# A change to a kernel

A Trainium2 kernel in raw Bass. Each change is traced through the code before it is run; then its result is given, and at the end why.

## The inputs

From the reference program:

~~~python
kernel_name = 'mk_metaformer_d2_conv_nhwc384_r4_db607d'
~~~

The reference program's inputs, by name, type and shape:

~~~text
x: float32 [16, 16, 16, 96]
L0_conv_qkv_w: float32 [288, 96]
L0_conv_qkv_b: float32 [288]
L0_conv_proj_w: float32 [96, 96]
L0_conv_proj_b: float32 [96]
L0_conv_logit_scale: float32 [12, 1, 1]
L0_conv_cpb_w1: float32 [128, 2]
L0_conv_cpb_b1: float32 [128]
L0_conv_cpb_w2: float32 [12, 128]
L0_ffn_W1: float32 [384, 96]
L0_ffn_b1: float32 [384]
L0_ffn_W2: float32 [96, 384]
L0_ffn_b2: float32 [96]
L1_conv_w_q: float32 [96, 96]
L1_conv_b_q: float32 [96]
L1_conv_w_off0: float32 [3, 3, 16, 96]
L1_conv_b_off0: float32 [96]
L1_conv_ln_g: float32 [96]
L1_conv_ln_b: float32 [96]
L1_conv_w_offp: float32 [16, 2]
L1_conv_w_k: float32 [96, 96]
L1_conv_b_k: float32 [96]
L1_conv_w_v: float32 [96, 96]
L1_conv_b_v: float32 [96]
L1_conv_w_o: float32 [96, 96]
L1_conv_b_o: float32 [96]
L1_ffn_gate_w: float32 [96, 4]
L1_ffn_gate_b: float32 [4]
L1_ffn_w1: float32 [4, 96, 384]
L1_ffn_b1: float32 [4, 384]
L1_ffn_w2: float32 [4, 384, 96]
L1_ffn_b2: float32 [4, 96]
~~~

## The kernel

This version passes the check below. Parts that the changes do not touch are left out, as marked.

~~~python
from contextlib import ExitStack
import concourse.bass as bass
from concourse import mybir
F32 = mybir.dt.float32
BF16 = mybir.dt.bfloat16
I32 = mybir.dt.int32
ALU = mybir.AluOpType
ACT = mybir.ActivationFunctionType
AX = mybir.AxisListType
RMAX = bass.bass_isa.ReduceOp.max
P = 128
IMAGES = 16
SIDE = 16
TOK = SIDE * SIDE
TILES = TOK // P
C = 96
HEADS = 12
HD = C // HEADS
PAIRS = HEADS // 2
SLOT = 64
SPLIT = 6 * HD
MASKROWS = 5
MAXCOL = SPLIT + MASKROWS
FULL = MAXCOL + 3
WIN = 64
# ... lines 26 to 33 left out
DG = 6
GC = C // DG
# ... lines 36 to 48 stand in the diff
        def sb(name, shape, dt=F32):
            return ctx.enter_context(nc.sbuf_tensor(name, shape, dt))
        ident = sb("ident", [P, P])
# ... lines 52 to 76 left out
        wkv = sb("wkv", [P, 2 * C])
        wo = sb("wo", [P, C])
        wg = sb("wg", [P, EXPERTS])
# ... lines 80 to 113 left out
        xraw = sb("xraw", [P, TILES, C])
        xin = sb("xin", [P, TILES, C])
        xres = sb("xres", [P, TILES, C])
# ... lines 117 to 119 left out
        b_xn = sb("b_xn", [P, TILES, C])
        f_xnt = sb("f_xnt", [P, TOK])
        b_xnt = sb("b_xnt", [P, TOK])
        xst = sb("xst", [P, TOK])
# ... lines 124 to 133 left out
        va = sb("va", [P, TILES, HEADS, 32])
        nm = sb("nm", [P, TILES, 2, PAIRS])
        nmr = sb("nmr", [P, TILES, 2, PAIRS])
        prob = sb("prob", [P, 4, 2, TOK])
        ot = sb("ot", [P, 3, TOK])
        rec = sb("rec", [P, TILES, HEADS])
        on = sb("on", [P, TILES, C])
        ont = sb("ont", [P, TOK])
        hb = sb("hb", [P, 3, MT, TOK])
        ycl = sb("ycl", [C, TOK])
        qpad = sb("qpad", [P, 3, SIDE + 2, SIDE])
        tn = sb("tn", [P, TILES, C])
        tnt = sb("tnt", [P, TOK])
        th = sb("th", [C, 2, TOK])
        hat = sb("hat", [C, 2, TOK])
        xz = sb("xz", [P, TILES, DG // 2, 2, 2 * GC])
# ... lines 150 to 155 stand in the diff
        eq = sb("eq", [P, TILES, EXPERTS, EXPERTS])
        acc = sb("acc", [P, TILES, C])
        ps = ctx.enter_context(nc.psum_tensor("ps", [P, 8, 512], F32))
        def bank_bf(b):
# ... lines 160 to 170 stand in the diff
            def __init__(self, name, n):
                self.sem = ctx.enter_context(nc.semaphore(name))
# ... lines 173 to 176 left out
        def signals(prefix, owner, **counts):
            for k, n in counts.items():
                made[prefix + k] = (Signal(prefix + k, n), owner)
        def plain_sem(name):
            return ctx.enter_context(nc.semaphore(name))
        weights_in = plain_sem("weights_in")
        bt_dma = plain_sem("bt_dma")
        bias_dma = plain_sem("bias_dma")
        setup_dve = plain_sem("setup_dve")
        setup_pool = plain_sem("setup_pool")
        setup_pe = plain_sem("setup_pe")
        setup_act = plain_sem("setup_act")
        gam = [plain_sem(f"gamma{n}") for n in range(2)]
        gam_all = [plain_sem(f"gamma_all{n}") for n in range(2)]
        gam_ready = [plain_sem(f"gamma_ready{n}") for n in range(2)]
        own_sems = {k: plain_sem(k) for k in ("dve_first", "dve_mid", "dve_last", "dve_sample", "pool_split")}
        signals("a_", "sp", x_in=48, x1_out=48)
        signals("a_", "dve", var=1, xn=1, qk=2, nm=2, prob=2, on=2, x1=1, var2=1, xn2=1, gm=1)
        signals("a_", "pool", rstd=1, va=1, split=1, rstd2=1)
        signals("a_", "act", xnt=1, sq=2, qkv_sb=2, v=1, copies=1, qt_sb=2, kt_sb=2, q2t_sb=2, exp=2, ot=1, ont=1,
                x2t_sb=1, y1_sb=1)
        signals("a_", "pe", xt=1, qkv=2, qt=2, kt=2, s=2, q2t=2, st=2, pv=1, otr=2, ontp=1, proj=1,
                x2t=1, y1=1)
# ... lines 200 to 212 stand in the diff
        def waits(eng, prefix, i):
            def w(name, k):
                sig = made[prefix + name][0]
                eng.wait_ge(sig.sem, sig.at(i, k))
            return w
# ... lines 218 to 221 left out
        settled = {k: plain_sem("settled_" + k) for k in ("sp", "pool", "pe")}
        def settle(eng, who):
            eng.sem_inc(settled[who], 1)
# ... lines 225 to 230 left out
        def run_pass(eng, order, behind, **parts):
            last = max(behind.values())
            def turn(j, there):
                turn_of(order, {c: p(j - behind[c]) for c, p in parts.items() if there(behind[c])})
            for j in range(1, last + 1):
                turn(j, lambda n: n < j)
            with eng.Fori(last + 1, IMAGES + 1) as j:
                turn(j, lambda n: True)
            for j in range(IMAGES + 1, IMAGES + last + 1):
                turn(j, lambda n: j - n <= IMAGES)
        def kept(i, k=0):
            return slots(i)[:, TILES * C * k:TILES * C * (k + 1)].rearrange("p (t c) -> p t c", c=C)
        def queries_keys(i):
            return slots(i)[:, TILES * C:3 * TILES * C].rearrange("p (n c) -> p n c", c=HD)
        def slots(i):
            return y1all[:, bass.ds(i - 1, 1)].rearrange("p a m n -> p (a m n)")
        class Own:
            def __init__(self, eng, sem):
                self.eng, self.sem, self.n = eng, own_sems[sem], 0
                eng.sem_clear(self.sem)
            def mark(self, ins):
                ins.then_inc(self.sem, 1)
                self.n += 1
                return self.n
            def wait(self, n):
                self.eng.wait_ge(self.sem, n)
            def link(self, ins):
                self.wait(self.mark(ins))
# ... lines 259 to 264 left out
        def _(sp):
            prime(sp, "sp")
            for t, name in loads:
                sp.dma_start(t[:], A[name]).then_inc(weights_in, 16)
            sp.wait_ge(setup_act, 2)
            sp.dma_start(bt_dram, bt_sb[:, :]).then_inc(bt_dma, 16)
            sp.wait_ge(bt_dma, 16)
            for rj in range(8):
                src = bass.AP(bt_dram.tensor, bt_dram.offset + rj * 15, [[1, 8], [REL, HEADS], [1, 7 * 15 + 8]])
                sp.dma_start(ebraw[rj * 8:rj * 8 + 8, :, 0:7 * 15 + 8], src).then_inc(bt_dma, 16)
            sp.wait_ge(setup_dve, DSETUP)
            sp.wait_ge(setup_pool, PZERO)
            for k in range(3):
                for t in range(TILES):
                    sp.dma_start(bias3[k:k + 1, :, t, :], bpart[:, k, 0:EXPERTS * C].rearrange("p (h n) -> p h n", h=2)).then_inc(bias_dma, 16)
                sp.dma_start(cbias3[k:k + 1, :], bpart[:, k, EXPERTS * C:]).then_inc(bias_dma, 16)
            cut = TOK - SHIFT * SIDE - P
            def shifted(i):
                base = (i - 1) * TOK
# ... lines 284 to 286 left out
            def project_a(i):
                w = waits(sp, "a_", i)
                w("xn", 0)
                settle(sp, "sp")
                for rows_, t, part in shifted(i):
                    sp.dma_start(xin[part, t, :], A["x"][rows_, :]).then_inc(S("a_x_in"), 16)
# ... lines 293 to 300 left out
            def finish_a(i):
                w = waits(sp, "a_", i)
# ... lines 303 to 305 left out
                settle(sp, "sp")
                for rows_, t, part in shifted(i):
                    sp.dma_start(x1_dram[rows_, :], xres[part, t, :]).then_inc(S("a_x1_out"), 16)
                for _ in range(ORDER_A.count("f") - 2):
                    yield
# ... lines 311 to 325 stand in the diff
                for axis in range(2):
                    sp.dma_start(hat_dram[axis].rearrange("r g q -> g r q"), hat[:, axis, :]).then_inc(S("c_hat_out"), 16)
                w("xst", 0)
# ... lines 329 to 346 stand in the diff
                    yield
            def experts_c(i):
                w = waits(sp, "c_", i)
                base = (i - 1) * TOK
                for _ in range(ORDER_C.count("e") - 1):
                    yield
                w("acc", 2)
# ... lines 354 to 360 stand in the diff
            g = nc.gpsimd
            prime(pool, "pool")
# ... lines 363 to 385 left out
            def power(half, ready):
                n = norms[half]
                g.tensor_tensor(n["rstd"][:], n["veps"][:], neghalf[:, 0:TILES], ALU.pow).then_inc(S(ready), 1)
            def values_in(w, values, ready):
                w("pv", 0)
                w("v", 1)
                settle(pool, "pool")
                g.tensor_copy(va[:, :, :, 0:HD], values).then_inc(ready, 1)
            def split(own, src, ready):
                st = stack[:].rearrange("p a t h c -> p (a t h) c")
# ... lines 396 to 406 left out
                g.tensor_copy(st[:, half[1], HD * 3:HD * 4], rs[:, half[1]]).then_inc(ready, 1)
# ... lines 408 to 423 left out
            def attend_a(i):
                values_in(waits(pool, "a_", i), v_new[:], S("a_va"))
# ... lines 426 to 435 left out
            run_pass(pool, ORDER_A, BEHIND_A, p=project_a, r=split_a, a=attend_a, f=finish_a)
            pool.wait_ge(gam[0], 1)
            g.partition_all_reduce(ggall[:, 0], gg[:, 0], P, RMAX).then_inc(gam_all[0], 1)
            pool.wait_ge(gam[1], 1)
# ... lines 440 to 447 stand in the diff
                w("var", 1)
                power("p", "c_rstd")
# ... lines 450 to 458 left out
                w("xst", 0)
                w("xn", 1)
                settle(pool, "pool")
                for odd in range(2):
                    ins = g.tensor_copy(xz[:, :, :, odd, GC * odd:GC * odd + GC],
# ... lines 464 to 500 stand in the diff
            v = nc.vector
            prime(dve, "dve")
# ... lines 503 to 525 left out
            for g in range(GROUPS):
                v.tensor_scalar(w1s[0:C, g1 * g:g1 * (g + 1)], w1[:, g1 * g:g1 * (g + 1)], wmean[0:C, 0, g:g + 1], None, ALU.subtract).then_inc(setup_dve, 1)
                v.tensor_scalar(w2s[:, :, gw * g:gw * (g + 1)], w2[:, :, gw * g:gw * (g + 1)], wmean[:, 1, g:g + 1], None, ALU.subtract).then_inc(setup_dve, 1)
# ... lines 529 to 538 left out
            def norm(half, own, srcs, eps, ready):
                n = norms[half]
                for t in range(TILES):
                    own.mark(v.bn_stats(n["stats"][:, t, :], srcs[t]))
                own.wait(own.n)
                for t in range(TILES):
                    own.mark(v.bn_aggr(n["mv"][:, t, :], n["stats"][:, t, :]))
                own.wait(own.n)
                v.tensor_scalar(n["veps"][:], n["mv"][:, :, 1], eps, None, ALU.add).then_inc(S(ready), 1)
            def normed(half, dst, srcs):
                n = norms[half]
                for t in range(TILES):
                    ins = v.tensor_scalar(dst[:, t, :], srcs[t], n["mv"][:, t, 0:1], n["rstd"][:, t:t + 1], ALU.subtract, ALU.mult)
                return ins
            def both(v_):
                return [v_[:, t, :] for t in range(TILES)]
            def negmax_parts(own, ts):
                part = lambda k: stack[:, 0, ts, :, MAXCOL + k].rearrange("p t (b a) -> p t a b", a=2)
# ... lines 557 to 642 left out
            def gammas(n, gm, qs):
# ... lines 644 to 650 left out
                v.tensor_copy(qs[:, 0:QIMG].rearrange("p (g n) -> p g n", n=GIMG),
                              gs[:, n].to_broadcast([P, GROUPS, GIMG])).then_inc(gam_ready[n], 1)
                dve.wait_ge(gam_ready[n], 1)
            dve.wait_ge(S("a_gm"), IMAGES + 1)
# ... lines 655 to 657 left out
            for n in range(QIMG + BLAG):
# ... lines 659 to 664 left out
                if n >= BLAG:
                    w("y2_sb", n - BLAG + 1)
                    v.tensor_reduce(gm2[0:C, n - BLAG:n - BLAG + 1], y2all[:, n - BLAG, :],
                                    AX.X, ALU.max, apply_absolute_value=True).then_inc(S("b_gm"), 1)
            dve.wait_ge(S("b_gm"), 2 * QIMG)
            gammas(1, gm2, qs2)
            def offsets_c(i):
                w = waits(dve, "c_", i)
# ... lines 673 to 675 left out
                v.tensor_scalar(ycl[:], ycl[:], -LIM, None, ALU.max).then_inc(S("c_ycl"), 1)
# ... lines 677 to 679 left out
                v.tensor_tensor(xin[:], xraw[:], tiles(0, C), ALU.add).then_inc(S("c_xadd"), 1)
# ... lines 681 to 686 left out
                normed("p", f_xn, both(xin)).then_inc(S("c_xn"), 1)
# ... lines 688 to 696 left out
                row = lambda x: x[:, :].rearrange("p (a c) -> p a c", a=1).to_broadcast([P, TILES, C])
                own.link(v.tensor_tensor(tn[:], tn[:], row(lng), ALU.mult))
                v.tensor_tensor(tn[:], tn[:], row(lnb), ALU.add).then_inc(S("c_cn"), 1)
# ... lines 700 to 702 left out
                w("hat_out", 0)
                w("tanh", 1)
                flat = lambda x: x[:].rearrange("p a n -> p (a n)")
                own.link(v.scalar_tensor_tensor(flat(th), flat(th), SIDE / 2.0, flat(posc), ALU.mult, ALU.add))
                own.link(v.scalar_tensor_tensor(flat(hat), flat(th), -1.0, flat(th), ALU.mult, ALU.min))
# ... lines 708 to 770 stand in the diff
                    mine = sc[:, t, :].to_broadcast([P, EXPERTS, EXPERTS])
                    own.mark(v.tensor_tensor(gt[:, t], other, mine, ALU.is_gt))
# ... lines 773 to 779 left out
                own.link(v.tensor_reduce(eq[:, :, :, 0], gt[:], AX.X, ALU.add))
                own.link(v.tensor_scalar(eq[:, :, :, 0], eq[:, :, :, 0], 1.5, None, ALU.is_lt))
                own.link(v.tensor_tensor(sc[:], sc[:], eq[:, :, :, 0], ALU.mult))
                yield
                own.link(v.tensor_reduce(scs[:], sc[:], AX.X, ALU.add))
# ... lines 785 to 791 stand in the diff
                        w("out", 0)
                    w("y", half + 1)
                    for e in range(2):
                        src = acc if half or e else xres
                        for t in range(TILES):
                            ins = v.scalar_tensor_tensor(acc[:, t, :], tiles(7, 2 * C)[:, t, C * e:C * e + C],
                                                         sc[:, t, 2 * half + e:2 * half + e + 1], src[:, t, :], ALU.mult, ALU.add)
                            if e == 0:
                                own.mark(ins)
                        if e == 0:
                            own.wait(own.n)
# ... lines 803 to 812 stand in the diff
            prime(act, "act")
# ... lines 814 to 838 left out
            def turned(w, sig, k, x, t, bank):
                w(sig, k)
                return a.copy(stackt[:, x, :, P * t:P * t + P], bank_bf(bank))
            def project_a(i):
# ... lines 843 to 845 left out
                a.copy(f_xnt[0:C, :], ps[0:C, 0, 0:TOK]).then_inc(S("a_xnt"), 1)
# ... lines 847 to 849 left out
                for t in range(TILES):
                    w("qkv", t + 1)
                    a.activation(sq[:, t].rearrange("p a h c -> p (a h c)"), ps[:, t, 0:2 * C], ACT.Square).then_inc(S("a_sq"), 1)
                    a.copy(qkv_sb[:, t, :], ps[:, t, 0:3 * C]).then_inc(S("a_qkv_sb"), 1)
                yield
                yield
            def split_a(i):
# ... lines 857 to 859 left out
                a.copy(v_new[:].rearrange("p t h c -> p t (h c)"), qkv_sb[:, :, 2 * C:3 * C]).then_inc(S("a_v"), 1)
# ... lines 861 to 865 left out
            def attend_a(i):
                w = waits(act, "a_", i)
                for t in range(TILES):
                    turned(w, "qt", t + 1, 0, t, 2 + 2 * t).then_inc(S("a_qt_sb"), 1)
                    turned(w, "kt", t + 1, 1, t, 3 + 2 * t).then_inc(S("a_kt_sb"), 1)
                yield
                yield
                for t in range(TILES):
                    turned(w, "q2t", t + 1, 0, t, 2 + 2 * t).then_inc(S("a_q2t_sb"), 1)
# ... lines 875 to 887 left out
            def finish_a(i):
# ... lines 889 to 891 left out
                a.copy(ont[0:C, :], ps[0:C, 6, 0:TOK]).then_inc(S("a_ont"), 1)
# ... lines 893 to 895 left out
                a.copy(b_xnt[0:C, :], ps[0:C, 6, 0:TOK]).then_inc(S("a_x2t_sb"), 1)
# ... lines 897 to 917 left out
            def offsets_c(i):
                w = waits(act, "c_", i)
# ... lines 920 to 922 left out
                a.copy(f_xnt[0:C, :], ps[0:C, 0, 0:TOK]).then_inc(S("c_xnt"), 1)
# ... lines 924 to 926 left out
                qc = ps[0:C, 0, 0:TOK].rearrange("p (r c) -> p r c", c=SIDE)
                a.copy(qpad[0:C, 0, 1:1 + SIDE, 1:SIDE], qc[:, :, 0:SIDE - 1])
                a.copy(qpad[0:C, 1, 1:1 + SIDE, :], qc)
                a.copy(qpad[0:C, 2, 1:1 + SIDE, 0:SIDE - 1], qc[:, :, 1:SIDE]).then_inc(S("c_qpad"), 1)
                a.copy(kept(i, 1), ps[:, 0, TOK:TOK + TILES * C].rearrange("p (t c) -> p t c", c=C)).then_inc(S("c_q_new"), 1)
# ... lines 932 to 939 left out
                a.copy(tnt[0:C, :], ps[0:C, 0, 0:TOK]).then_inc(S("c_tnt"), 1)
                yield
                w("offs", 1)
                a.activation(th[:].rearrange("p a n -> p (a n)"), ps[0:C, 0, :], ACT.Tanh).then_inc(S("c_tanh"), 1)
# ... lines 944 to 982 stand in the diff
                    a.activation(prob[:, u % 4].rearrange("p b n -> p (b n)"), ps[:, 4 + u % 2, :], ACT.Exp,
# ... lines 984 to 1006 stand in the diff
                        w("h1", 2 * e + k + 1)
                        a.activation(hb[:, e % 2].rearrange("p m n -> p (m n)")[:, 2 * TOK * k:2 * TOK * k + n_], ps[:, 6, 0:n_],
                                     ACT.Gelu).then_inc(S("c_h"), 1)
                        yield
# ... lines 1011 to 1017 stand in the diff
            prime(pe, "pe")
            def mm(o, l, r, start=True, stop=True):
                return m.matmul(o, l, r, start=start, stop=stop)
            def turn(bank, x, t):
                for b in range(PAIRS):
                    ins = m.transpose(bank_bf(bank)[:, b, :], stack[:, x, t].rearrange("p h c -> p (h c)")[:, P * b:P * b + P], identb[:])
                return ins
            def cols(t):
                return slice(P * t, P * t + P)
# ... lines 1027 to 1029 left out
            mm(ps[0:C, 0, 0:GROUPS], onesm[0:C, 0:C], wsum[0:C, :]).then_inc(setup_pe, 1)
            pe.wait_ge(setup_dve, 8)
            mm(ps[:, 0, 0:GROUPS], onesm[:, :], wsum[:, :]).then_inc(setup_pe, 1)
            mm(ps[:, 1, 0:REL], cpb_w1[:], table[:]).then_inc(setup_pe, 1)
            pe.wait_ge(setup_act, 1)
            mm(ps[0:HEADS, 2, 0:REL], cpb_w2[:], hid_t[:]).then_inc(setup_pe, 1)
# ... lines 1036 to 1045 left out
            def project_a(i):
# ... lines 1047 to 1055 left out
                for t in range(TILES):
                    mm(ps[:, t, 0:3 * C], f_xnt[:, cols(t)], wqkv[:]).then_inc(S("a_qkv"), 1)
# ... lines 1058 to 1062 left out
            def attend_a(i):
# ... lines 1064 to 1067 left out
                for t in range(TILES):
                    turn(2 + 2 * t, 0, t).then_inc(S("a_qt"), 1)
                    turn(3 + 2 * t, 1, t).then_inc(S("a_kt"), 1)
# ... lines 1071 to 1099 left out
                for t in range(TILES):
                    w("prob", t + 1)
                    settle(pe, "pe")
                    for h in range(HEADS):
                        for k in range(2):
                            at = (h % 2) * PAIRS * WIN + (h // 2) * WIN
                            to = (3 * t + h // 4) * WIN
# ... lines 1107 to 1149 left out
            def offsets_c(i):
                w = waits(pe, "c_", i)
# ... lines 1152 to 1164 left out
                mm(ps[0:C, 0, 0:TOK], wq[:], f_xnt[:]).then_inc(S("c_qc"), 1)
# ... lines 1166 to 1188 left out
                w("tnt", 1)
                for k in range(2):
                    ins = mm(ps[0:C, 0, TOK * k:TOK * k + TOK], woffp[:, k, :], tnt[:])
                ins.then_inc(S("c_offs"), 1)
# ... lines 1193 to 1281 stand in the diff
                for t in range(TILES):
                    for s in range(3):
# ... lines 1284 to 1321 stand in the diff
                        for k in range(MT):
                            ins = mm(tiles(7, 2 * C)[:, t, C * (e % 2):C * (e % 2) + C], hb[:, e % 2, k, cols(t)], we2[:, e, k, :],
# ... lines 1324 to 1330 left out
                for e in range(1, EXPERTS):
# ... lines 1332 to 1334 left out
                    yield
                    up(e, 1)
# ... lines 1337 to 1343 stand in the diff
    c["ident"] = np.eye(P, dtype=np.float32)
    perm = np.zeros((P, P), np.float32)
# ... lines 1346 to 1377 left out
def _layout(a):
    import numpy as np
    row = lambda v: np.asarray(v).reshape(1, -1)
# ... lines 1381 to 1398 left out
    w0 = np.asarray(a["L1_conv_w_off0"]).reshape(9, GC, C)
    wc = np.zeros((C, 9, C), w0.dtype)
    wp = np.asarray(a["L1_conv_w_offp"])
    wf = np.zeros((C, 2, C), wp.dtype)
# ... lines 1403 to 1410 stand in the diff
    L["wkv"] = full(np.concatenate([a["L1_conv_w_k"], a["L1_conv_w_v"]], 1),
                   np.concatenate([row(a["L1_conv_b_k"]), row(a["L1_conv_b_v"])], 1))
    L["wo"] = full(a["L1_conv_w_o"], row(a["L1_conv_b_o"]))
    L["wg"] = full(a["L1_ffn_gate_w"], row(a["L1_ffn_gate_b"]))
# ... lines 1415 to 1435 left out
~~~

## The check

Each version is built for the chip and then run in the instruction-level simulator with its race detector on. The run must end, and the outputs must be finite and agree with the reference within bounds. A version can fail by a data race, a semaphore race, a deadlock, NaN or inf, wrong values, a read of memory that it has not written, or a refusal by the build. The simulator fills memory that was never written with NaN and refuses most reads of bytes that still belong to an earlier tile.

## Change 1, to the kernel above

~~~diff
--- before.py
+++ after.py
@@ -36,13 +36,13 @@
 EXPERTS = 4
 REL = 15 * 15
 SHIFT = 4
-ORDER_A = "afafpfaafprfrarpp"
-ORDER_C = "eeeoeeosaeaasaseeeoaaeeeaooseoeaokokkeaeassaaooaaoaoao"
+ORDER_A = "apfaffapfrarpfapr"
+ORDER_C = "eeeeeeeeeeeeaaaaaaaaaaaakkkbbbbbbbbbsssssssssoooooooooooo"
 HBUFS = 3
 YBANKS = 4
 BLAG = 2
 BEHIND_A = dict(p=0, r=1, a=2, f=3)
-BEHIND_C = dict(o=0, s=1, k=2, a=3, e=4)
+BEHIND_C = dict(o=0, s=1, k=2, b=2, a=3, e=4)
 def build_program(nc, A, out):
     ctx = ExitStack()
     with ctx:
@@ -150,6 +150,7 @@
         haty = sb("haty", [P, TILES, DG, TOK])
         hatx = sb("hatx", [P, DG, TOK])
         sc = sb("sc", [P, TILES, EXPERTS])
+        gl = sb("gl", [P, TILES, EXPERTS])
         scm = sb("scm", [P, TILES])
         scs = sb("scs", [P, TILES])
         gt = sb("gt", [P, TILES, EXPERTS, EXPERTS])
@@ -160,11 +161,9 @@
             return ps[:, b, 0:384].bitcast(BF16).rearrange("p (a c) -> p a c", c=P)
         def tile_probs(t):
             return prob[:, 2 * t:2 * t + 2].rearrange("p a b c -> p (a b c)")[:, 0:HEADS * WIN]
-        def score_bank(n):
-            return 2 if n % 2 else 4
         def tiles(b, n):
             return ps[:, b, 0:TILES * n].rearrange("p (t c) -> p t c", c=n)
-        x1_dram = nc.dram_tensor("x1_scratch", [IMAGES * TOK, C], F32).ap()
+        x1_dram = nc.dram_tensor("x1_scratch", [(IMAGES + 1) * TOK, C], F32).ap()
         hat_dram = nc.dram_tensor("hat_scratch", [2, SIDE, DG, TOK], F32).ap()
         bt_dram = nc.dram_tensor("bt_scratch", [HEADS, REL], F32).ap()
         class Signal:
@@ -200,13 +199,13 @@
         signals("b_", "dve", cl=QIMG, gm=QIMG)
         signals("b_", "act", h=QIMG, y2_sb=QIMG)
         signals("b_", "pe", y2=QIMG)
-        signals("c_", "sp", x_in=16, hat_out=32, hat_in=48, out=16)
-        signals("c_", "dve", ycl=1, xadd=1, var=1, xn=1, cvar=1, cn=1, hat=1, mul=4, nm=12, parts=1,
+        signals("c_", "sp", x_in=16, hat_out=32, hat_in0=48, hat_in1=48, out=16)
+        signals("c_", "dve", ycl=1, xadd=1, var=1, xn=1, cvar=1, cn=1, hat=1, mul=DG, nm=12, parts=1,
                 on=2, x3=1, var3=1, xn3=1, gsub=1, acc=2)
-        signals("c_", "pool", rstd=1, crstd=1, xz=1, pmul=2, va=1, split=1, rstd3=1)
-        signals("c_", "act", xnt=1, qpad=1, q_new=1, cg=1, tnt=1, tanh=1, xst_sb=1, k_sb=1, v=1,
+        signals("c_", "pool", rstd=1, crstd=1, xz=1, va=1, split=1, rstd3=1)
+        signals("c_", "act", xnt=1, qpad=1, q_new=1, cg=1, tnt=1, tanh=1, xst_sb=1, kv_sb=2,
                 copies=1, qt_sb=2, kt_sb=2, q2t_sb=2, exp=12, ot=3, ont=1, x3t_sb=1, gexp=1, h=8)
-        signals("c_", "pe", yt=1, xt=1, qc=1, q=1, conv=1, tt=1, offs=1, xst=1, kv=1,
+        signals("c_", "pe", yt=1, xt=1, qc=1, q=1, conv=1, tt=1, offs=1, xst=1, kv=2,
                 qt=2, kt=2, s=12, q2t=2, st=12, pv=12, otr=2, ontp=1, proj=1, x3t=1, gate=1, h1=8, y=2)
         def S(name):
             return made[name][0].sem
@@ -311,15 +310,14 @@
             run_pass(sp, ORDER_A, BEHIND_A, p=project_a, r=split_a, a=attend_a, f=finish_a)
             sp.wait_ge(S("a_x1_out"), (IMAGES + 1) * 48)
             sp.wait_ge(gam_ready[1], 1)
+            sp.dma_start(xraw[:, :, :], x1_dram[0:TOK, :].rearrange("(t p) c -> p t c", p=P)).then_inc(S("c_x_in"), 16)
             def offsets_c(i):
                 w = waits(sp, "c_", i)
-                base = (i - 1) * TOK
-                w("xadd", 0)
+                yield
+                w("xadd", 1)
                 settle(sp, "sp")
-                sp.dma_start(xraw[:, :, :], x1_dram[bass.ds(base, TOK), :].rearrange("(t p) c -> p t c", p=P)).then_inc(S("c_x_in"), 16)
-                yield
-                yield
-                for _ in range(ORDER_C.count("o") - 3):
+                sp.dma_start(xraw[:, :, :], x1_dram[bass.ds(i * TOK, TOK), :].rearrange("(t p) c -> p t c", p=P)).then_inc(S("c_x_in"), 16)
+                for _ in range(ORDER_C.count("o") - 2):
                     yield
                 w("hat", 1)
                 settle(sp, "sp")
@@ -329,18 +327,23 @@
                 settle(sp, "sp")
                 w("hat_out", 32)
                 settle(sp, "sp")
-                row = DG * TOK
-                src = bass.AP(hat_dram.tensor, hat_dram.offset + SIDE * row, [[0, SIDE // 2], [row, SIDE], [1, row]])
-                sp.dma_start(hatx[:].rearrange("p g q -> p (g q)"), src).then_inc(S("c_hat_in"), 16)
-                for t in range(TILES):
-                    src = bass.AP(hat_dram.tensor, hat_dram.offset + t * (SIDE // 2) * row, [[row, SIDE // 2], [0, SIDE], [1, row]])
-                    sp.dma_start(haty[:, t].rearrange("p g q -> p (g q)"), src).then_inc(S("c_hat_in"), 16)
+                row, part = DG * TOK, DG // 2 * TOK
+                for odd in range(2):
+                    gs_ = slice(odd * DG // 2, (odd + 1) * DG // 2)
+                    src = bass.AP(hat_dram.tensor, hat_dram.offset + SIDE * row + odd * part, [[0, SIDE // 2], [row, SIDE], [1, part]])
+                    sp.dma_start(hatx[:, gs_].rearrange("p g q -> p (g q)"), src).then_inc(S("c_hat_in%d" % odd), 16)
+                    for t in range(TILES):
+                        src = bass.AP(hat_dram.tensor, hat_dram.offset + t * (SIDE // 2) * row + odd * part, [[row, SIDE // 2], [0, SIDE], [1, part]])
+                        sp.dma_start(haty[:, t, gs_].rearrange("p g q -> p (g q)"), src).then_inc(S("c_hat_in%d" % odd), 16)
                 yield
             def sample_c(i):
                 for _ in range(ORDER_C.count("s")):
                     yield
             def split_c(i):
-                for _ in range(3):
+                for _ in range(ORDER_C.count("k")):
+                    yield
+            def scores_c(i):
+                for _ in range(ORDER_C.count("b")):
                     yield
             def attend_c(i):
                 for _ in range(ORDER_C.count("a")):
@@ -354,7 +357,7 @@
                 settle(sp, "sp")
                 sp.dma_start(out[bass.ds(base, TOK), :].rearrange("(t p) c -> p t c", p=P), acc[:, :, :]).then_inc(S("c_out"), 16)
                 yield
-            run_pass(sp, ORDER_C, BEHIND_C, o=offsets_c, s=sample_c, k=split_c, a=attend_c, e=experts_c)
+            run_pass(sp, ORDER_C, BEHIND_C, o=offsets_c, s=sample_c, k=split_c, b=scores_c, a=attend_c, e=experts_c)
             sp.wait_ge(S("c_out"), (IMAGES + 1) * 16)
         @block.gpsimd
         def _(pool):
@@ -440,8 +443,6 @@
             g.partition_all_reduce(ggall[:, 1], gg[:, 1], P, RMAX).then_inc(gam_all[1], 1)
             g.memset(stack[:, :, :, :, SPLIT:MAXCOL], 0.0).then_inc(setup_pool, 1)
             pool.wait_ge(setup_pool, PSETUP + 1)
-            def weights(g_):
-                return haty[:, :, g_, :], hatx[:, g_:g_ + 1, :].to_broadcast([P, TILES, TOK])
             def offsets_c(i):
                 w = waits(pool, "c_", i)
                 yield
@@ -464,37 +465,37 @@
                                         f_xn[:].rearrange("p t (b a k) -> p t b a k", a=2, k=GC)[:, :, :, odd, :])
                 ins.then_inc(S("c_xz"), 1)
                 yield
-                yield
             def sample_c(i):
-                w = waits(pool, "c_", i)
-                w("hat_in", 48)
-                for g_ in (1, 3):
-                    y, x = weights(g_)
-                    g.tensor_tensor(y, y, x, ALU.mult).then_inc(S("c_pmul"), 1)
-                    yield
-                for _ in range(ORDER_C.count("s") - 2):
+                for _ in range(ORDER_C.count("s")):
                     yield
             def split_c(i):
                 w = waits(pool, "c_", i)
                 own = Own(pool, "pool_split")
-                w("k_sb", 1)
+                w("kv_sb", 2)
                 w("q_new", 1)
                 w("q2t", 0)
                 settle(pool, "pool")
                 yield from split(own, queries_keys(i), S("c_split"))
                 yield
+            def scores_c(i):
+                for _ in range(ORDER_C.count("b")):
+                    yield
             def attend_c(i):
-                values_in(waits(pool, "c_", i), kept(i, 3).rearrange("p t (h c) -> p t h c", c=HD), S("c_va"))
-                for _ in range(16):
-                    yield
-            def experts_c(i):
                 w = waits(pool, "c_", i)
-                yield
+                w("pv", 0)
+                w("kv_sb", 2)
+                settle(pool, "pool")
+                g.tensor_copy(va[:, :, :, 0:HD], kept(i, 3).rearrange("p t (h c) -> p t h c", c=HD)).then_inc(S("c_va"), 1)
+                for _ in range(9):
+                    yield
                 w("var3", 1)
                 power("s", "c_rstd3")
-                for _ in range(15):
-                    yield
-            run_pass(pool, ORDER_C, BEHIND_C, o=offsets_c, s=sample_c, k=split_c, a=attend_c, e=experts_c)
+                for _ in range(ORDER_C.count("a") - 9):
+                    yield
+            def experts_c(i):
+                for _ in range(ORDER_C.count("e")):
+                    yield
+            run_pass(pool, ORDER_C, BEHIND_C, o=offsets_c, s=sample_c, k=split_c, b=scores_c, a=attend_c, e=experts_c)
         @block.vector
         def _(dve):
             import math
@@ -708,63 +709,66 @@
                 v.tensor_scalar(flat(hat), flat(hat), 1.0, 0.0, ALU.add, ALU.max).then_inc(S("c_hat"), 1)
                 yield
                 yield
-                yield
             def sample_c(i):
                 w = waits(dve, "c_", i)
-                w("hat_in", 48)
-                for g in (0, 2, 4, 5):
+                for g in range(DG):
+                    if g % 3 == 0:
+                        w("hat_in%d" % (g // 3), 48)
                     x = hatx[:, g:g + 1, :].to_broadcast([P, TILES, TOK])
                     v.tensor_tensor(haty[:, :, g, :], haty[:, :, g, :], x, ALU.mult).then_inc(S("c_mul"), 1)
                     yield
-                for _ in range(ORDER_C.count("s") - 4):
+                for _ in range(ORDER_C.count("s") - DG):
                     yield
             def split_c(i):
-                for _ in range(3):
-                    yield
-            def attend_c(i):
+                for _ in range(ORDER_C.count("k")):
+                    yield
+            def scores_c(i):
                 w = waits(dve, "c_", i)
                 own = Own(dve, "dve_mid")
+                yield
                 yield
                 for u in range(12):
                     t, pq, a = u // 6, u // 2 % 3, u % 2
                     w("s", u + 1)
-                    v.tensor_reduce(nm[:, t, a, 2 * pq:2 * pq + 2], ps[:, score_bank(u // 2) + a, :].rearrange("p (b n) -> p b n", n=TOK),
+                    v.tensor_reduce(nm[:, t, a, 2 * pq:2 * pq + 2], ps[:, 2 + a, :].rearrange("p (b n) -> p b n", n=TOK),
                                     AX.X, ALU.max, negate=True).then_inc(S("c_nm"), 1)
                     if a:
                         yield
                 w("nm", 12)
                 negmax_parts(own, slice(0, TILES)).then_inc(S("c_parts"), 1)
                 yield
-                for u in range(6):
-                    yield
-                yield
+            def attend_c(i):
+                w = waits(dve, "c_", i)
+                own = Own(dve, "dve_last")
+                for _ in range(7):
+                    yield
                 w("ontp", 0)
                 for t in range(TILES):
                     w("otr", t + 1)
                     divide(own, t, 4 + t).then_inc(S("c_on"), 1)
                 yield
+                yield
+                w("proj", 1)
+                w("acc", -1)
+                v.tensor_tensor(xres[:], kept(i), tiles(5, C), ALU.add).then_inc(S("c_x3"), 1)
+                w("x3", 1)
+                norm("s", own, both(xres), 1e-5, "c_var3")
+                yield
+                w("rstd3", 1)
+                normed("s", b_xn, both(xres)).then_inc(S("c_xn3"), 1)
+                yield
+                w("gate", 1)
+                own.link(v.tensor_copy(gl[:], tiles(5, EXPERTS)))
+                own.link(v.tensor_reduce(scm[:], gl[:], AX.X, ALU.max))
+                v.tensor_tensor(gl[:], gl[:], scm[:].to_broadcast([P, TILES, EXPERTS]), ALU.subtract).then_inc(S("c_gsub"), 1)
+                yield
             def experts_c(i):
                 w = waits(dve, "c_", i)
-                own = Own(dve, "dve_last")
-                yield
-                w("proj", 1)
-                w("acc", 0)
-                v.tensor_tensor(xres[:], kept(i), tiles(7, C), ALU.add).then_inc(S("c_x3"), 1)
-                w("x3", 1)
-                norm("s", own, both(xres), 1e-5, "c_var3")
-                yield
-                w("rstd3", 1)
-                normed("s", b_xn, both(xres)).then_inc(S("c_xn3"), 1)
-                yield
-                w("gate", 1)
-                own.link(v.tensor_copy(sc[:], tiles(7, EXPERTS)))
-                own.link(v.tensor_reduce(scm[:], sc[:], AX.X, ALU.max))
-                v.tensor_tensor(sc[:], sc[:], scm[:].to_broadcast([P, TILES, EXPERTS]), ALU.subtract).then_inc(S("c_gsub"), 1)
-                yield
+                own = Own(dve, "dve_first")
                 w("gexp", 1)
-                own.link(v.tensor_reduce(scs[:], sc[:], AX.X, ALU.add))
+                own.link(v.tensor_reduce(scs[:], gl[:], AX.X, ALU.add))
                 own.link(v.reciprocal(scs[:], scs[:]))
-                own.link(v.tensor_tensor(sc[:], sc[:], scs[:].to_broadcast([P, TILES, EXPERTS]), ALU.mult))
+                own.link(v.tensor_tensor(sc[:], gl[:], scs[:].to_broadcast([P, TILES, EXPERTS]), ALU.mult))
                 yield
                 for t in range(TILES):
                     other = sc[:, t:t + 1, :].to_broadcast([P, EXPERTS, EXPERTS])
@@ -785,7 +789,7 @@
                 own.link(v.tensor_scalar(scs[:], scs[:], 1e-9, None, ALU.add))
                 own.link(v.reciprocal(scs[:], scs[:]))
                 own.link(v.tensor_tensor(sc[:], sc[:], scs[:].to_broadcast([P, TILES, EXPERTS]), ALU.mult))
-                for _ in range(3):
+                for _ in range(4):
                     yield
                 for half in range(2):
                     if half == 0:
@@ -803,10 +807,10 @@
                     ins.then_inc(S("c_acc"), 1)
                     if half == 0:
                         w("acc", 1)
-                        for _ in range(5):
+                        for _ in range(ORDER_C.count("e") - 8):
                             yield
                 yield
-            run_pass(dve, ORDER_C, BEHIND_C, o=offsets_c, s=sample_c, k=split_c, a=attend_c, e=experts_c)
+            run_pass(dve, ORDER_C, BEHIND_C, o=offsets_c, s=sample_c, k=split_c, b=scores_c, a=attend_c, e=experts_c)
         @block.scalar
         def _(act):
             a = nc.scalar
@@ -944,39 +948,45 @@
                 yield
                 yield
                 yield
-                yield
             def sample_c(i):
                 w = waits(act, "c_", i)
-                for _ in range(ORDER_C.count("s") - 2):
+                for _ in range(7):
                     yield
                 w("xst", 1)
                 a.copy(xst[0:C, :], ps[0:C, 1, 0:TOK]).then_inc(S("c_xst_sb"), 1)
-                yield
-                w("kv", 1)
-                kv = tiles(1, 2 * C)
-                a.copy(kept(i, 2), kv[:, :, 0:C]).then_inc(S("c_k_sb"), 1)
-                a.copy(kept(i, 3), kv[:, :, C:2 * C]).then_inc(S("c_v"), 1)
-                yield
+                for t in range(TILES):
+                    w("kv", t + 1)
+                    a.copy(slots(i)[:, 2 * TILES * C:].rearrange("p (a t c) -> p t a c", a=2, c=C)[:, t],
+                           ps[:, 1, 0:2 * C].rearrange("p (a c) -> p a c", a=2)).then_inc(S("c_kv_sb"), 1)
+                    yield
             def split_c(i):
                 w = waits(act, "c_", i)
                 w("q2t", 0)
                 w("q_new", 1)
-                w("k_sb", 1)
+                w("kv_sb", 2)
                 copies(queries_keys(i), S("c_copies"))
-                for _ in range(3):
-                    yield
+                for _ in range(ORDER_C.count("k")):
+                    yield
+            def scores_c(i):
+                w = waits(act, "c_", i)
+                w("st", 0)
+                for t in range(TILES):
+                    turned(w, "qt", t + 1, 0, t, 2).then_inc(S("c_qt_sb"), 1)
+                    turned(w, "kt", t + 1, 1, t, 3).then_inc(S("c_kt_sb"), 1)
+                    yield
+                for _ in range(6):
+                    yield
+                for t in range(TILES):
+                    turned(w, "q2t", t + 1, 0, t, 2 + t).then_inc(S("c_q2t_sb"), 1)
+                yield
             def attend_c(i):
                 w = waits(act, "c_", i)
-                for t in range(TILES):
-                    turned(w, "qt", t + 1, 0, t, 2 + 2 * t).then_inc(S("c_qt_sb"), 1)
-                    turned(w, "kt", t + 1, 1, t, 3 + 2 * t).then_inc(S("c_kt_sb"), 1)
-                yield
-                for u in range(6):
-                    yield
-                for t in range(TILES):
-                    turned(w, "q2t", t + 1, 0, t, 2 + t).then_inc(S("c_q2t_sb"), 1)
-                yield
+                def values_out(s):
+                    w("pv", 4 * (s + 1))
+                    a.copy(ot[:, s, :], ps[:, 1, TOK:2 * TOK]).then_inc(S("c_ot"), 1)
                 for u in range(12):
+                    if u in (6, 10):
+                        values_out(u // 4 - 1)
                     w("st", u + 1)
                     if u >= 4:
                         w("pv", u - 3)
@@ -984,23 +994,22 @@
                                  scale=float(HD) ** -0.5).then_inc(S("c_exp"), 1)
                     if u % 2:
                         yield
-                for s in range(3):
-                    w("pv", (8, 8, 12)[s])
-                    a.copy(ot[:, s, :], ps[:, 2 + s // 2, TOK * (s % 2):TOK * (s % 2) + TOK]).then_inc(S("c_ot"), 1)
-                yield
+                values_out(2)
+                yield
+                yield
+                w("ontp", 1)
+                a.copy(ont[0:C, :], ps[0:C, 4, 0:TOK]).then_inc(S("c_ont"), 1)
+                yield
+                yield
+                w("x3t", 1)
+                w("h1", 0)
+                a.copy(b_xnt[0:C, :], ps[0:C, 4, 0:TOK]).then_inc(S("c_x3t_sb"), 1)
+                yield
+                w("gsub", 1)
+                a.activation(gl[:], gl[:], ACT.Exp).then_inc(S("c_gexp"), 1)
                 yield
             def experts_c(i):
                 w = waits(act, "c_", i)
-                w("ontp", 1)
-                a.copy(ont[0:C, :], ps[0:C, 6, 0:TOK]).then_inc(S("c_ont"), 1)
-                yield
-                yield
-                yield
-                w("x3t", 1)
-                a.copy(b_xnt[0:C, :], ps[0:C, 6, 0:TOK]).then_inc(S("c_x3t_sb"), 1)
-                w("gsub", 1)
-                a.activation(sc[:], sc[:], ACT.Exp).then_inc(S("c_gexp"), 1)
-                yield
                 for e in range(EXPERTS):
                     for k in range(2):
                         n_ = (2, 1)[k] * TOK
@@ -1011,7 +1020,7 @@
                         if e and k == 0:
                             yield
                 yield
-            run_pass(act, ORDER_C, BEHIND_C, o=offsets_c, s=sample_c, k=split_c, a=attend_c, e=experts_c)
+            run_pass(act, ORDER_C, BEHIND_C, o=offsets_c, s=sample_c, k=split_c, b=scores_c, a=attend_c, e=experts_c)
         @block.tensor
         def _(pe):
             m = nc.tensor
@@ -1193,89 +1202,95 @@
                 yield
                 yield
                 yield
-                yield
             def sample_c(i):
                 w = waits(pe, "c_", i)
-                yield
-                yield
-                yield
-                w("v", 0)
+                for _ in range(3):
+                    yield
+                w("kv_sb", 0)
                 w("xz", 1)
                 for odd in range(2):
-                    w("mul", (3, 4)[odd])
-                    if odd:
-                        w("pmul", 2)
+                    w("mul", 3 * (odd + 1))
                     settle(pe, "pe")
                     for t in range(TILES):
                         for b in range(DG // 2):
-                            ins = mm(ps[32 * b:32 * b + 32, 1, 0:TOK], xz[:, t, b, odd, :], haty[:, t, 2 * b + odd, :],
+                            ins = mm(ps[32 * b:32 * b + 32, 1, 0:TOK], xz[:, t, b, odd, :], haty[:, t, DG // 2 * odd + b, :],
                                      t == 0 and odd == 0, t == TILES - 1 and odd == 1)
                     if odd == 0:
-                        yield
+                        for _ in range(3):
+                            yield
                 ins.then_inc(S("c_xst"), 1)
                 yield
                 w("xst_sb", 1)
                 for t in range(TILES):
-                    ins = mm(tiles(1, 2 * C)[:, t, :], xst[:, cols(t)], wkv[:])
-                ins.then_inc(S("c_kv"), 1)
-                yield
+                    if t:
+                        w("kv_sb", t)
+                    mm(ps[:, 1, 0:2 * C], xst[:, cols(t)], wkv[:]).then_inc(S("c_kv"), 1)
+                    yield
             def split_c(i):
-                for _ in range(3):
-                    yield
-            def attend_c(i):
+                for _ in range(ORDER_C.count("k")):
+                    yield
+            def scores_c(i):
                 w = waits(pe, "c_", i)
                 w("split", 1)
                 w("copies", 1)
-                w("ot", 0)
-                w("on", 0)
-                for t in range(TILES):
-                    turn(2 + 2 * t, 0, t).then_inc(S("c_qt"), 1)
-                    turn(3 + 2 * t, 1, t).then_inc(S("c_kt"), 1)
-                yield
+                w("q2t_sb", 0)
+                for t in range(TILES):
+                    if t:
+                        w("qt_sb", t)
+                        w("kt_sb", t)
+                        settle(pe, "pe")
+                    turn(2, 0, t).then_inc(S("c_qt"), 1)
+                    turn(3, 1, t).then_inc(S("c_kt"), 1)
+                    yield
                 w("qt_sb", 2)
                 w("kt_sb", 2)
+                settle(pe, "pe")
                 for n in range(6):
                     t, pq = n // 3, n % 3
-                    if n >= 2:
-                        w("nm", 2 * (n - 1))
-                    for b in range(2):
-                        for a in range(2):
-                            r = slice(SLOT * a, SLOT * a + SPLIT)
-                            ins = mm(ps[:, score_bank(n) + a, TOK * b:TOK * b + TOK],
+                    for a in range(2):
+                        if n:
+                            w("nm", 2 * (n - 1) + a + 1)
+                        r = slice(SLOT * a, SLOT * a + SPLIT)
+                        for b in range(2):
+                            ins = mm(ps[:, 2 + a, TOK * b:TOK * b + TOK],
                                      stackt[r, 0, 2 * pq + b, cols(t)], stackt[r, 1, 2 * pq + b, :])
-                            if b:
-                                ins.then_inc(S("c_s"), 1)
+                        ins.then_inc(S("c_s"), 1)
                     yield
                 w("parts", 1)
                 for t in range(TILES):
                     turn(2 + t, 0, t).then_inc(S("c_q2t"), 1)
                 yield
-                w("q2t_sb", 2)
-                w("va", 1)
+            def attend_c(i):
+                w = waits(pe, "c_", i)
                 def values(n):
                     pq, k = n // 2, n % 2
+                    if k == 0:
+                        w("ot", pq)
+                    w("exp", 2 * n + 2)
+                    settle(pe, "pe")
                     for b in range(2):
                         for a in range(2):
                             h = 2 * b + a
-                            ins = mm(ps[32 * h:32 * h + 32, 2 + pq // 2, TOK * (pq % 2):TOK * (pq % 2) + TOK],
+                            ins = mm(ps[32 * h:32 * h + 32, 1, TOK:2 * TOK],
                                      va[:, k, 4 * pq + h, :], prob[:, (2 * n + a) % 4, b, :], k == 0, k == 1)
                             if b:
                                 ins.then_inc(S("c_pv"), 1)
+                w("q2t_sb", 2)
+                w("gsub", 0)
+                w("va", 1)
                 for n in range(6):
                     pq, k = n // 2, n % 2
-                    if n >= 1:
-                        w("exp", 2 * n)
-                    for b in range(2):
-                        for a in range(2):
-                            r = slice(SLOT * a, SLOT * a + FULL)
+                    for a in range(2):
+                        if n:
+                            w("exp", 2 * (n - 1) + a + 1)
+                        r = slice(SLOT * a, SLOT * a + FULL)
+                        for b in range(2):
                             ins = mm(ps[:, 4 + a, TOK * b:TOK * b + TOK],
                                      stackt[r, 1, 2 * pq + b, cols(k)], stackt[r, 0, 2 * pq + b, :])
-                            if b:
-                                ins.then_inc(S("c_st"), 1)
-                    if n >= 1:
+                        ins.then_inc(S("c_st"), 1)
+                    if n:
                         values(n - 1)
                     yield
-                w("exp", 12)
                 values(5)
                 yield
                 w("ot", 3)
@@ -1284,38 +1299,38 @@
                         ins = m.transpose(ps[:, 4 + t, cols(s)], ot[:, s, cols(t)], ident[:])
                     ins.then_inc(S("c_otr"), 1)
                 yield
+                w("on", 2)
+                for t in range(TILES):
+                    ins = m.transpose(ps[0:C, 4, cols(t)], on[:, t, :], ident[:])
+                ins.then_inc(S("c_ontp"), 1)
+                yield
+                w("ont", 1)
+                for t in range(TILES):
+                    ins = mm(tiles(5, C)[:, t, :], ont[:, cols(t)], wo[:])
+                ins.then_inc(S("c_proj"), 1)
+                yield
+                w("xn3", 1)
+                for t in range(TILES):
+                    ins = m.transpose(ps[0:C, 4, cols(t)], b_xn[:, t, :], ident[:])
+                ins.then_inc(S("c_x3t"), 1)
+                yield
+                w("x3t_sb", 1)
+                for t in range(TILES):
+                    ins = mm(tiles(5, EXPERTS)[:, t, :], b_xnt[:, cols(t)], wg[:])
+                ins.then_inc(S("c_gate"), 1)
+                yield
             def experts_c(i):
                 w = waits(pe, "c_", i)
-                w("acc", 0)
-                w("on", 2)
-                for t in range(TILES):
-                    ins = m.transpose(ps[0:C, 6, cols(t)], on[:, t, :], ident[:])
-                ins.then_inc(S("c_ontp"), 1)
-                yield
-                w("ont", 1)
-                for t in range(TILES):
-                    ins = mm(tiles(7, C)[:, t, :], ont[:, cols(t)], wo[:])
-                ins.then_inc(S("c_proj"), 1)
-                yield
-                w("xn3", 1)
-                for t in range(TILES):
-                    ins = m.transpose(ps[0:C, 6, cols(t)], b_xn[:, t, :], ident[:])
-                ins.then_inc(S("c_x3t"), 1)
-                yield
-                w("x3t_sb", 1)
-                for t in range(TILES):
-                    ins = mm(tiles(7, EXPERTS)[:, t, :], b_xnt[:, cols(t)], wg[:])
-                ins.then_inc(S("c_gate"), 1)
-                yield
                 def up(e, k):
-                    if e or k:
-                        w("h", 2 * e + k)
+                    if e == 0 and k == 0:
+                        w("x3t_sb", 1)
+                    w("h", 2 * e + k)
                     for m_ in (0, 1) if k == 0 else (2,):
                         ins = mm(ps[:, 6, TOK * (m_ % 2):TOK * (m_ % 2) + TOK], we1[:, e, cols(m_)], b_xnt[:])
                     ins.then_inc(S("c_h1"), 1)
                 def down(e):
                     if e % 2 == 0:
-                        w(*(("gsub", 1), ("acc", 1))[e // 2])
+                        w("acc", e // 2)
                         mm(ps[:, 7, 0:TILES * 2 * C], onesb[:], bias3[:, e // 2].rearrange("p t n -> p (t n)"), True, False)
                     w("h", 2 * e + 2)
                     for t in range(TILES):
@@ -1337,7 +1352,7 @@
                     yield
                 down(EXPERTS - 1)
                 yield
-            run_pass(pe, ORDER_C, BEHIND_C, o=offsets_c, s=sample_c, k=split_c, a=attend_c, e=experts_c)
+            run_pass(pe, ORDER_C, BEHIND_C, o=offsets_c, s=sample_c, k=split_c, b=scores_c, a=attend_c, e=experts_c)
 def _constants():
     import numpy as np
     c = {}
@@ -1403,8 +1418,10 @@
     for g in range(DG):
         s = slice(GC * g, GC * g + GC)
         wc[s, :, s] = w0[:, :, s].transpose(1, 0, 2)
-        wf[s, 0, s] = np.broadcast_to(wp[:, 0:1], (GC, SIDE))
-        wf[s, 1, s] = np.broadcast_to(wp[:, 1:2], (GC, SIDE))
+        place = g % 2 * (DG // 2) + g // 2
+        to = slice(SIDE * place, SIDE * place + SIDE)
+        wf[s, 0, to] = np.broadcast_to(wp[:, 0:1], (GC, SIDE))
+        wf[s, 1, to] = np.broadcast_to(wp[:, 1:2], (GC, SIDE))
     L["wconv"], L["woffp"] = full(wc), full(wf)
     L["lng"] = np.ascontiguousarray(np.broadcast_to(row(a["L1_conv_ln_g"]), (P, C)))
     L["lnb"] = np.ascontiguousarray(np.broadcast_to(row(a["L1_conv_ln_b"]), (P, C)))
~~~

### Trace

1. The hunks, in order.
 - `ORDER_A` and `ORDER_C` are rewritten, part `b` is added to `BEHIND_C`, and `gl` is added.
 - `score_bank` goes, and `x1_dram` gains 256 rows.
 - Signals: `hat_in0/1`, `mul=6`, `kv=2` and `kv_sb=2` come in; `pmul`, `k_sb` and `c_v` go.
 - SP: `xraw` is prefetched one image ahead, and the hat loads are split.
 - Pool: no multiply; `va` waits on `kv_sb`; `rstd3` moves to `a`.
 - DVE: six multiplies; `scores_c` uses banks 2 and 3; norm and gate move to `a`.
 - ACT and PE: PV goes to bank 1, upper half; projection and gate go to banks 4 and 5; `kv` goes one tile at a time.
 - Host: `woffp` columns are permuted.

2. Step counts. The new `ORDER_C` has e12 a12 k3 b9 s9 o12.
 - PE `a`: six pairs, values(5), otr, ontp, proj, x3t, gate = 12. ACT `a`: 6+2+2+1+1 = 12. DVE `a`: 7+5 = 12. Pool `a`: 9+3 = 12.
 - `b`: DVE 2+6+1, ACT 2+6+1, PE 2+6+1, all 9.
 - `s`: DVE 6+3, ACT 7+2, PE 3+3+1+2, all 9.
 - `o` loses one yield on every engine, 13 to 12; SP has 1+10+1.
 - `e`: PE and ACT lose their first four steps, 16 to 12. DVE shows 1+1+4+4+1 = 11. The old code by the same count showed 15 of 16, so one yield is in the omitted lines, and 12 results.

3. Can the new order cycle? Each C part is contiguous and every engine takes the parts in the same order, so a wait on an earlier part points backwards. `Own` clears cannot fall inside another part using the same semaphore, even if `offsets_c` also uses `dve_first`. For pass A the counts stay a5 f5 p4 r3. The new p3 comes after r1 and r2 but before r3, where the old one came after r3. The ACT copy of `qkv_sb` in p3 follows the r steps at 10 and 12. The waits deciding the rest are left out.

4. PV in one half bank. Does ACT/PE deadlock?
 - PE n=0 issues ST 1 and 2. At n=1 it waits for exp 1 and 2, issues ST 3 and 4, and values(0) gives pv 2. At n=2, exp 3 and 4, ST 5 and 6, values(1) gives pv 4.
 - ACT u=4 needs st 5 and pv 1; u=5 needs st 6 and pv 2. At u=6 `values_out(0)` needs pv 4, which exists.
 - PE n=3 waits for exp 5 and 6, then values(2) waits `w("ot", pq)` = 1, given before u=6.
 - u=10 needs pv 8 from values(3), which waits only for exp 8. The last is values(5), with exp 12 and then pv 12. No cycle.

5. Bank 1 is shared by `s` and `a`. PE leaves `a` only after `w("ot", 3)`, so `s` cannot write while ACT drains PV. In the next turn values(0) waits for exp 2, which ACT issues after the kv copies of `s`. The Trainium skill's TensorE page gives ACT a strict FIFO, so the bank is released. The accumulation of `s` is contiguous on PE. Values start at k=0 in four different quadrants, so no open group loses its bits.

6. Banks 2 and 3. S for n waits `w("nm", 2 * (n - 1) + a + 1)`: n=1, a=0 needs nm 1; n=5, a=1 needs nm 10. DVE reads bank `2 + a` in the same numbering. The first turn waits `q2t_sb` of the previous image; the second waits `qt_sb` and `kt_sb` 1. `stackt` is protected by ACT's `w("st", 0)`, because `b` follows `a` of the previous image.

7. Banks 4 and 5. ontp into 4 follows `w("on", 2)`; proj into 5 follows `ont`. x3t follows `xn3`; gate follows `x3t_sb`, so x3 has already read bank 5. The next image's ST waits `w("gsub", 0)`, which closes the gate read. Bank 7 now belongs to experts alone, with `w("acc", e // 2)`; bank 6 has `w("h", ...)`.

8. `xres` with `w("acc", -1)`: x3 of image i follows e of i-1 on DVE. Its target is the first acc of i-1, whose half 0 reads `xres`; half 1 reads `acc`. This is enough. `gl` passes from DVE copy to `gsub`, ACT exp, `gexp` and DVE experts; the next copy to `gl` follows on the same DVE after linked reads. `b_xnt` is rewritten only after `w("h1", 0)`.

9. Sampling. Host place is g%2*3 + g//2, so g = 2b+odd lands at 3*odd+b, exactly the PE index `DG // 2 * odd + b`. `hatx` and each tile of `haty` receive 3*256 = 768 elements per half; three DMAs give 48 per semaphore. DVE waits at g=0 and g=3; PE waits mul 3 and 6. `xz` keeps the real group order, which matches `2b+odd`. Position constants built in omitted lines are not visible.

10. K and V. The slot tail is 2*2*96 = 384 elements of 768; index a=0 gives `kept(i, 2)` and a=1 gives `kept(i, 3)`. PE t=1 waits `kv_sb` 1. Pool and ACT wait `kv_sb` 2 before reading.

11. Prefetch. The initial load brings image 1. In o(i), after `w("xadd", 1)`, image i+1 is loaded: i=1 reads rows 256 to 511, i=8 rows 2048 to 2303, i=16 rows 4096 to 4351. The last range is inside 17*256 = 4352 rows, so it is in bounds. Is it written? The printed stores in `finish_a` fill images 1 to 16 only, so this final DMA copies unfilled DRAM into `xraw`. Is it consumed? `xadd` of image 16 precedes it and no image 17 exists, so nothing printed computes on it. What stays open is whether the check objects to the copy itself.

12. Space and legality. `gl` adds 32 bytes per partition. ACT Exp works in SBUF; Pool touches no PSUM; matmul outputs fit one bank.

13. Weighing. No cycle, missing wait or wrong index appears in the printed lines. The riskiest new access is the last prefetch of rows 4096 to 4351. It is in bounds and unconsumed, but unwritten, so G or E remains a real chance. The unseen waits of pass A are the second risk. The riskiest new on-chip sharing, bank 1, is closed by `w("ot", 3)` and the exp waits. A pass is slightly more likely.

Verdict before the run: it passes the check (chance of passing: 60 in 100).

### Result

The version produced NaN or inf.

~~~text
NonfiniteError: x1_scratch has 24576 nan elements, 100%
~~~

## Trying a fix

Step 11 found this fault: 24576 is 256 rows × 96 columns, the whole range 4096 to 4351 that the prefetch of `offsets_c(16)` reads from `x1_scratch`. The repair writes those rows once, finite, before the loop, because i = 16 runs inside `Fori` and cannot be skipped statically.

~~~diff
--- before.py
+++ after.py
@@ -182,4 +182,5 @@
         bt_dma = plain_sem("bt_dma")
         bias_dma = plain_sem("bias_dma")
+        x1_pad = plain_sem("x1_pad")
         setup_dve = plain_sem("setup_dve")
         setup_pool = plain_sem("setup_pool")
@@ -311,4 +312,6 @@
             sp.wait_ge(S("a_x1_out"), (IMAGES + 1) * 48)
             sp.wait_ge(gam_ready[1], 1)
+            sp.dma_start(x1_dram[IMAGES * TOK:(IMAGES + 1) * TOK, :], A["x"][0:TOK, :]).then_inc(x1_pad, 16)
+            sp.wait_ge(x1_pad, 16)
             sp.dma_start(xraw[:, :, :], x1_dram[0:TOK, :].rearrange("(t p) c -> p t c", p=P)).then_inc(S("c_x_in"), 16)
             def offsets_c(i):
~~~

The extra rows receive finite input data, and SP waits for the full count of 16 before any prefetch, so the last read finds written bytes that no later addition uses. One semaphore is added, while the change removed three named signals and added two in their place. A DRAM to DRAM copy is new here. Output values were not compared before, so a wrong value or a late race could still show; passing is likelier. Chance of passing: 77 in 100.

The patched version passed the check.

The pass confirms that defined rows satisfy the check; it was not run on a chip. No used result changes, so the patch only quiets the check. The first `xraw` load now also waits on `x1_pad`, although it does not read those rows. The forecast's "removed three named signals and added two" is false: `hat_in`, `pmul`, `k_sb` and `v` went, and `hat_in0`, `hat_in1` and `kv_sb` came.

## Why change 1 failed

The rule that decides the case is that a copy is itself judged: a DMA source that was never written is NaN in the simulator, and the run ends there even when nothing uses the copy. The fill comes from the stated check, the objection to the copy from the message. Before the change the load used `base = (i - 1) * TOK`, so its last range was one that `finish_a` had stored.

On a chip the last prefetch stays in bounds and lands in `xraw` after the last `xadd`, so leftover DRAM bytes would reach no printed computation.

The trace in hindsight. Step 11 reached the exact read and then stopped: "What stays open is whether the check objects to the copy itself." Step 13 weighed this as an open risk and forecast a pass. The forecast leaned towards bytes which feed no arithmetic going unjudged. The check as stated lists both NaN or inf and a read of memory that the version has not written. The last trip makes that read on every schedule, so this was a certain unwritten read and not one risk among others.

The step counts hold on a recount: twelve for `a`, nine for `b` and `s`, and the 768-element hat halves. The failing run stopped at this fault, so it says nothing about whether the waits of what had not yet run suffice; the patched version's pass supports the other steps' waits in the simulator only.

To carry over. When a load becomes a prefetch one iteration ahead, run its last trip and find who writes those source bytes; enlarging the buffer cures the bounds but leaves the added rows unwritten, and this check rejects the copy even when nobody uses it.
